# A change to a kernel

A Trainium2 kernel in raw Bass. Each change is traced through the code before it is run; then its result is given, and at the end why.

## The inputs

The reference program's inputs, by name, type and shape:

~~~text
L0_attn_inputs: float32 [4, 1024, 128]
L0_attn_nu_log: float32 [128]
L0_attn_theta_log: float32 [128]
L0_attn_B_re: float32 [128, 128]
L0_attn_B_im: float32 [128, 128]
L0_attn_C_re: float32 [128, 128]
L0_attn_C_im: float32 [128, 128]
L0_attn_D: float32 [128]
L0_attn_gamma_log: float32 [128]
L0_ffn_router_w: float32 [8, 128]
L0_ffn_router_b: float32 [8]
L0_ffn_w1: float32 [8, 1024, 128]
L0_ffn_b1: float32 [8, 1024]
L0_ffn_w2: float32 [8, 128, 512]
L0_ffn_b2: float32 [8, 128]
~~~

## The kernel

This version passes the check below. Parts that the changes do not touch are left out, as marked.

~~~python
from contextlib import ExitStack
import concourse.bass as bass
from concourse import mybir
FP32 = mybir.dt.float32
FP16 = mybir.dt.float16
I32 = mybir.dt.int32
ACT = mybir.ActivationFunctionType
ALU = mybir.AluOpType
AX = mybir.AxisListType.X
P = 128
BATCH, SEQ = 4, 1024
TOK = BATCH * SEQ
GT = SEQ // P
NE, HID, TOPK = 8, 512, 2
HB = HID // P
SLOT = 256
NTILE = TOPK * TOK // SLOT + NE - 1
REG = TOK + SLOT
ROWW = P + 2
WS = 16.0
OUTSIDE = 1 << 20
BIG = 3.0e38
TWO_PI = 6.283185307179586
PI = 3.14159274
LOG2_E, LN2_HIGH, LN2_LOW = 1.4426950408889634, 0.693359375, -2.12194440e-4
TWO_PI_PARTS = (6.28125, 0.0019350051879882812, 3.0199159819e-7)
EPS = 1e-5
BUFS = 2
STEP = 4
PEEL = 6
H0, H1 = 1, 1 + (NTILE - PEEL) // STEP
REST = PEEL + (H1 - H0) * STEP
HALF = SEQ // 2
CHUNK = 4
NC = SEQ // CHUNK
CQ = GT // CHUNK
TURNS = SEQ.bit_length() - 1
def macaron_block(nc, x, nu_log, theta_log, b_re, b_im, c_re_t, c_im_t, d_vec, gamma_log,
                  router_t, router_b, w1_t, b1_t, w2_t, b2, out):
    ctx = ExitStack()
    with ctx:
        def sb(name, shape, dt=FP32):
            return ctx.enter_context(nc.sbuf_tensor(name, shape, dt))
        def sem(name):
            return ctx.enter_context(nc.semaphore(name))
        rows_dram = [nc.dram_tensor(f"rows{f}", [NE * REG + SLOT, ROWW], FP32, kind="Internal").ap() for f in range(2)]
        y_dram = [nc.dram_tensor(f"y{f}", [TOPK * TOK, P], FP32, kind="Internal").ap() for f in range(2)]
        xres = sb("xres", [P, BATCH, GT, P])
        yin = sb("yin", [P, 2, TOPK, GT, P])
        xn = sb("xn", [P, 2, GT, P])
        xnt = sb("xnt", [P, 3, SEQ])
        rows = sb("rows", [P, TOPK, BATCH, GT, ROWW])
        bn = sb("bn", [P, GT, 6])
        mv = sb("mv", [P, 2, GT, 2])
# ... lines 55 to 58 left out
        ident = sb("ident", [P, P])
        ident16 = sb("ident16", [P, P], FP16)
        before = sb("before", [P, P], FP16)
        ones16 = sb("ones16", [P, P], FP16)
        w1h = sb("w1h", [P, NE * 2 * HID], FP16)
        w1l = sb("w1l", [P, NE * 2 * HID], FP16)
# ... lines 65 to 73 left out
        rev_f = sb("rev_f", [P, 2 * NE + NTILE])
        dest_i = sb("dest_i", [P, TOPK, BATCH, GT], I32)
        lg = sb("lg", [P, GT, NE])
        m1 = sb("m1", [P, GT])
# ... lines 78 to 87 left out
        den = sb("den", [P, GT])
        wk = sb("wk", [P, TOPK, GT])
        slotf = sb("slotf", [P, GT, NE])
        slot1 = sb("slot1", [P, GT])
        slot_i = sb("slot_i", [P, TOPK, 2, BATCH, GT], I32)
        cnt = sb("cnt", [P, NE])
        cnt_i = sb("cnt_i", [P, NE], I32)
# ... lines 95 to 101 left out
        toff_i = sb("toff_i", [P, 2, NTILE], I32)
        tex_i = sb("tex_i", [P, 2, NTILE], I32)
        pad_i = sb("pad_i", [P, 2, NE], I32)
        padrow = sb("padrow", [P, 2, ROWW])
        xt = sb("xt", [P, STEP, 2, ROWW])
        dest = sb("dest", [P, STEP, 2], I32)
        weight = sb("weight", [P, STEP, 2])
        xt_t = sb("xt_t", [P, BUFS, 2, SLOT], FP16)
        gate = sb("gate", [P, HB, SLOT])
        act = sb("act", [P, HB, SLOT])
        yout = sb("yout", [P, STEP, 2, P])
        b_pow = sb("b_pow", [P, 2, CHUNK, P])
        bt_pow = sb("bt_pow", [P, 2, CHUNK, P])
        c_pow = sb("c_pow", [P, 2, CHUNK + 1, P])
        k_lag = sb("k_lag", [P, CHUNK, P])
        diag_d = sb("diag_d", [P, P])
        vec = sb("vec", [P, 4])
        lam = sb("lam", [P, 4])
        double = sb("double", [P, TURNS])
        trig = sb("trig", [P, 8, TURNS])
        turns_i = sb("turns_i", [P, TURNS], I32)
        ex = sb("ex", [P, 3, 4])
        ex_i = sb("ex_i", [P, 2, 4], I32)
        radius = sb("radius", [P, 3])
        power = sb("power", [P, 4, CHUNK])
        ctab = sb("ctab", [P, NC])
        stab = sb("stab", [P, NC])
        states = sb("states", [P, 2, 2, NC + 1])
        b2b = yin[0:2, 0, :, :, :].rearrange("p k t d -> p k (t d)")
        b2h = yin[0:2, 1, :, :, :].rearrange("p k t d -> p k (t d)").bitcast(FP16)
        ge_hi, ge_lo = [b[:, :, :].rearrange("p j s -> p (j s)")[:, 0:NTILE * NE].rearrange("p (t e) -> p t e", e=NE)
                        for b in (gate, act)]
        gate_flat, act_flat = [b[:, :, :].rearrange("p j s -> p (j s)") for b in (gate, act)]
        rot = [gate_flat[:, i * NC:(i + 1) * NC] for i in range(4)]
        yre, yim = [act_flat[:, i * NC:(i + 1) * NC] for i in range(2)]
        scaled = [b[:, i * P:(i + 1) * P] for b in (gate_flat, act_flat) for i in range(2 * HID // P)]
        acth = sb("acth", [P, BUFS, HB, SLOT], FP16)
        actl = sb("actl", [P, BUFS, HB, SLOT], FP16)
        bank = [ctx.enter_context(nc.psum_tensor(f"bank{i}", [P, 512], FP32)) for i in range(8)]
        up_ps, y_ps, t_ps = bank[0:4], bank[4:6], bank[6:8]
        rows16 = rows[:, :, :, :, 0:P].bitcast(FP16)
        xt16 = xt[:, :, :, 0:P].bitcast(FP16)
        logit_ps, rank_ps = bank[2], bank[3]
        t16 = [t[:, :].bitcast(FP16) for t in t_ps]
        s_xin = [sem(f"s_xin{g}") for g in range(BATCH)]
        s_small = sem("s_small")
        s_w = [sem(f"s_w{i}") for i in range(2)]
        s_pool = sem("s_pool")
        s_b2 = sem("s_b2")
        s_const = sem("s_const")
        s_ones = sem("s_ones")
        s_wh = sem("s_wh")
        s_wl = sem("s_wl")
        s_b1u = sem("s_b1u")
        s_rstd = sem("s_rstd")
        s_xn = sem("s_xn")
        s_tr = sem("s_tr")
        s_xnt = sem("s_xnt")
        s_hi = sem("s_hi")
        s_low = sem("s_low")
        s_ypair = sem("s_ypair")
        s_logit = sem("s_logit")
        s_lg = sem("s_lg")
        s_dif = sem("s_dif")
        s_edif = sem("s_edif")
        s_oh = sem("s_oh")
        s_rank = sem("s_rank")
        s_slot = sem("s_slot")
        s_sent = sem("s_sent")
        s_cnt = sem("s_cnt")
        s_tab = sem("s_tab")
        s_pad = sem("s_pad")
        s_chain = sem("s_chain")
        s_xt = [sem(f"s_xt{i}") for i in range(STEP)]
        s_t = sem("s_t")
        s_xtt = sem("s_xtt")
        s_dest = sem("s_dest")
        s_bias = [sem(f"s_bias{i}") for i in range(STEP)]
        s_up = [sem(f"s_up{j}") for j in range(HB)]
        s_gate = [sem(f"s_gate{j}") for j in range(HB)]
        s_act = [sem(f"s_act{j}") for j in range(HB)]
        s_acth = [sem(f"s_acth{i}") for i in range(2)]
        s_actl = [sem(f"s_actl{i}") for i in range(2)]
        s_down = sem("s_down")
        s_yout = sem("s_yout")
        s_ygo = sem("s_ygo")
        s_xgo = sem("s_xgo")
        s_ysent = [sem(f"s_ysent{i}") for i in range(STEP)]
        s_yin = [sem(f"s_yin{i}") for i in range(2)]
        s_x1 = sem("s_x1")
        s_x1_pool = sem("s_x1_pool")
        s_row = sem("s_row")
        s_bpow = sem("s_bpow")
        s_btr = sem("s_btr")
        s_bt = sem("s_bt")
        s_bu = sem("s_bu")
        s_bud = sem("s_bud")
        s_prod = sem("s_prod")
        s_cx = sem("s_cx")
        s_x2 = sem("s_x2")
        s_x3 = sem("s_x3")
        s_out = sem("s_out")
        order = [("ffn", 0, g) for g in range(BATCH)]
        order += [("lru", 0, 0), ("lru", 0, 1)]
        for g in range(BATCH):
            order += [("ffn", 1, g)] + ([("lru", 0, g + 2)] if g + 2 < BATCH else [])
        number = {inst: n for n, inst in enumerate(order)}
        def xnt_of(n):
            kind, f, g = order[n]
            return g % 2 if kind == "lru" else 2
        def sent_before(f, tile):
            count = lambda n: (n - tile % STEP + STEP - 1) // STEP
            return f * count(NTILE) + count(tile)
        def added(n):
            if 0 < n < BATCH:
                return s_x1_pool, n
            return s_x1, 1 if n == 0 else n - BATCH + 2
        def wait(eng, semaphore, value):
            if not (isinstance(value, int) and value <= 0):
                eng.wait_ge(semaphore, value)
        def expert_tiles(eng, f, tile):
            def peeled(t):
                tile(t, t, lambda u: f * NTILE + t + u, lambda u, each: each * sent_before(f, t + u))
            for t in range(PEEL):
                peeled(t)
            with eng.Fori(H0, H1) as h:
                made = {}
                def value(step, const):
                    if (step, const) not in made:
                        made[step, const] = eng.snap(h * step + const)
                    return made[step, const]
                for t in range(PEEL, PEEL + STEP):
                    tile(t, value(STEP, t - STEP), lambda u: value(STEP, f * NTILE + t + u - STEP),
                         lambda u, each: value(each, each * (sent_before(f, t + u) - 1)))
            for t in range(REST, NTILE):
                peeled(t)
        block = ctx.enter_context(nc.Block())
        @block.sync
        def _(sp):
            small = [(rwt[:, :], router_t), (rbb[:, :], router_b.partition_broadcast(P)),
                     (b1g[:, :, :], b1_t), (b2b[:, 0, :], b2.partition_broadcast(2)),
                     (b_pow[:, 0, 0, :], b_re), (b_pow[:, 1, 0, :], b_im), (c_pow[:, 0, 0, :], c_re_t), (c_pow[:, 1, 0, :], c_im_t),
                     (vec[:, 0:1], nu_log), (vec[:, 1:2], theta_log), (vec[:, 3:4], d_vec), (vec[:, 2:3], gamma_log)]
            for g in range(BATCH):
                for c in range(2):
                    ts = slice(c * GT // 2, (c + 1) * GT // 2)
                    sp.dma_start(xres[:, g, ts, :], x[g].rearrange("(p t) d -> p t d", p=P)[:, ts, :])\
                        .then_inc(s_xin[g], 16)
                if g == 0:
                    for dst, src in small:
                        sp.dma_start(dst, src).then_inc(s_small, 16)
            for e in range(NE):
                if e >= 2:
                    sp.wait_ge(s_wl, 2 * (e - 1))
                sp.dma_start(wst[:, e % 2, 0:2 * HID], w1_t[:, e, :]).then_inc(s_w[e % 2], 16)
                sp.dma_start(wst[:, e % 2, 2 * HID:], w2_t[:, e, :]).then_inc(s_w[e % 2], 16)
            for f in range(2):
                sp.wait_ge(s_tab, f + 1)
                for e in range(NE):
                    row0 = sp.value_load(pad_i[0:1, f, e:e + 1], min_val=0, max_val=NE * REG - SLOT)
                    sp.dma_start(rows_dram[f][bass.ds(row0, SLOT), :].rearrange("(p r) w -> p r w", r=2),
                                 padrow[:, :, :]).then_inc(s_pad, 16)
                sp.dma_start(rows_dram[f][NE * REG:NE * REG + SLOT, :].rearrange("(p r) w -> p r w", r=2),
                             padrow[:, :, :]).then_inc(s_pad, 16)
                sp.wait_ge(s_sent, 16 * TOPK * BATCH * GT * (f + 1))
                sp.wait_ge(s_pad, 16 * (NE + 1) * (f + 1))
                def load(t, s, n, dma):
                    row0 = sp.value_load(toff_i[0:1, f, bass.ds(s, 1)], min_val=0, max_val=NE * REG)
                    wait(sp, s_t, n(1 - STEP))
                    wait(sp, s_dest, n(1 - STEP))
                    sp.dma_start(xt[:, t % STEP, :, :],
                                 rows_dram[f][bass.ds(row0, SLOT), :].rearrange("(p r) w -> p r w", r=2))\
                        .then_inc(s_xt[t % STEP], 16)
                    expert = sp.value_load(tex_i[0:1, f, bass.ds(s, 1)], min_val=0, max_val=NE - 1)
                    wait(sp, s_act[HB - 1], n(1 - STEP))
                    sp.dma_start(bias[:, t % STEP, :].unsqueeze(1), b1g[:, bass.ds(expert, 1), :])\
                        .then_inc(s_bias[t % STEP], 16)
                sp.wait_ge(s_b1u, 1)
                expert_tiles(sp, f, load)
                for t in range(NTILE - STEP, NTILE):
                    sp.wait_ge(s_ysent[t % STEP], 32 * (sent_before(f, t) + 1))
                for g in range(BATCH):
                    n = f * BATCH + g
                    if n >= 2:
                        sp.wait_ge(*added(n - 2))
                    for k in range(TOPK):
                        sp.dma_start(yin[:, n % 2, k, :, :],
                                     y_dram[f].rearrange("(k b p t) d -> k b p t d", k=TOPK, b=BATCH, p=P)[k, g])\
                            .then_inc(s_yin[n % 2], 16)
            for g in range(BATCH):
                sp.wait_ge(*added(BATCH + g))
                sp.dma_start(out[g].rearrange("(p t) d -> p t d", p=P), xres[:, g, :, :]).then_inc(s_out, 16)
            sp.wait_ge(s_out, 16 * BATCH)
        @block.gpsimd
        def _(pool):
            pool.memset(ident[:, :], 0.0).then_inc(s_pool, 1)
            pool.memset(before[:, :], 1.0).then_inc(s_pool, 1)
            pool.iota(rev_i[:, 0:NE], pattern=[[-1, NE]], base=NE, channel_multiplier=0).then_inc(s_pool, 1)
            pool.iota(rev_i[:, NE:2 * NE], pattern=[[REG, NE]], base=0, channel_multiplier=0).then_inc(s_pool, 1)
            pool.iota(rev_i[:, 2 * NE:], pattern=[[1, NTILE]], base=0, channel_multiplier=0).then_inc(s_pool, 1)
            pool.iota(dest_i[:, :, :, :], pattern=[[TOK, TOPK], [SEQ, BATCH], [1, GT]], base=0,
                      channel_multiplier=GT).then_inc(s_pool, 1)
            pool.wait_ge(s_pool, 2)
            pool.affine_select(out=ident[:, :], in_=ident[:, :], compare_op=ALU.not_equal, fill=1.0, base=0,
                               pattern=[[-1, P]], channel_multiplier=1).then_inc(s_pool, 1)
            pool.affine_select(out=before[:, :], in_=before[:, :], compare_op=ALU.is_gt, fill=0.0, base=0,
                               pattern=[[1, P]], channel_multiplier=-1).then_inc(s_pool, 1)
            pool.memset(ones16[:, :], 1.0).then_inc(s_pool, 1)
            for m in range(TURNS):
                ins = pool.memset(double[:, m:m + 1], float(1 << m))
            ins.then_inc(s_pool, 1)
            def send_rows(f, g):
                pool.wait_ge(s_slot, f * BATCH + g + 1)
                for k in range(TOPK):
                    if k > 0:
                        pool.wait_ge(s_row, f * BATCH + g + 1)
                    for t in range(GT):
                        pool.indirect_dma_start(
                            out=rows_dram[f], out_offset=bass.IndirectOffsetOnAxis(ap=slot_i[:, k, f, g, t:t + 1], axis=0),
                            in_=rows[:, k, g, t, :], in_offset=None).then_inc(s_sent, 16)
            last_row = pool.to_reg(TOPK * TOK - 1)
            def take_meta(t, n, dma):
                pool.wait_ge(s_xt[t % STEP], dma(STEP, 16))
                wait(pool, s_ysent[t % STEP], dma(0, 32))
                pool.sem_inc(s_xgo, 1)
                pool.tensor_copy(dest[:, t % STEP, :], xt[:, t % STEP, :, P])
                pool.tensor_copy(weight[:, t % STEP, :], xt[:, t % STEP, :, P + 1]).then_inc(s_dest, 1)
            def send_y(f, t, n):
                pool.wait_ge(s_yout, n(1))
                pool.sem_inc(s_ygo, 1)
                for r in range(2):
                    pool.indirect_dma_start(
                        out=y_dram[f],
                        out_offset=bass.IndirectOffsetOnAxis(ap=dest[:, t % STEP, r:r + 1], axis=0),
                        in_=yout[:, t % STEP, r, :], in_offset=None, bounds_check=last_row,
                        oob_is_err=False).then_inc(s_ysent[t % STEP], 16)
            def pair_outputs(f, g):
                n = f * BATCH + g
                pool.wait_ge(s_yin[n % 2], 16 * TOPK * (n // 2 + 1))
                pool.tensor_tensor(yin[:, n % 2, 0, :, :], yin[:, n % 2, 0, :, :], yin[:, n % 2, 1, :, :],
                                   ALU.add).then_inc(s_ypair, 1)
            def add_outputs(f, g):
                n = f * BATCH + g
                pool.wait_ge(s_ypair, n + 1)
                pool.tensor_tensor(xres[:, g, :, :], xres[:, g, :, :], yin[:, n % 2, 0, :, :], ALU.add)\
                    .then_inc(s_x1_pool, 1)
            for f in range(2):
                for g in range(BATCH):
                    send_rows(f, g)
                take_meta(0, lambda u: f * NTILE + u, lambda u, each: each * sent_before(f, u))
                def tile(t, s, n, dma):
                    if t + 1 < NTILE:
                        take_meta(t + 1, lambda u: n(u + 1), lambda u, each: dma(u + 1, each))
                    send_y(f, t, n)
                expert_tiles(pool, f, tile)
                for g in range(BATCH):
                    pair_outputs(f, g)
                    if f == 0 and g > 0:
                        add_outputs(f, g)
        @block.scalar
        def _(act_e):
            def normalise(n):
                kind, f, g = order[n]
                act_e.wait_ge(s_rstd, n + 1)
                if n >= 2:
                    act_e.wait_ge(s_tr, 2 * (n - 1))
                    kind2, f2, g2 = order[n - 2]
                    if kind2 == "ffn":
                        act_e.wait_ge(s_low, f2 * BATCH + g2 + 1)
                for t in range(GT):
                    ins = nc.scalar.activation(xn[:, n % 2, t, :], xres[:, g, t, :], ACT.Identity,
                                               scale=rstd[:, n % 2, t:t + 1], bias=shift[:, n % 2, t:t + 1])
                    if t % 4 == 3:
                        ins.then_inc(s_xn, 1)
            def transposed(n):
                kind, f, g = order[n]
                if kind == "ffn" and f * BATCH + g > 0:
                    act_e.wait_ge(s_logit, f * BATCH + g)
                if kind == "lru" and g >= 2:
                    act_e.wait_ge(s_cx, 2 * (g - 1))
                for c in range(2):
                    act_e.wait_ge(s_tr, 2 * n + c + 1)
                    nc.scalar.copy(xnt[:, xnt_of(n), c * HALF:(c + 1) * HALF], t_ps[c][:, :]).then_inc(s_xnt, 1)
            def high_part(f, g):
                n = number["ffn", f, g]
                act_e.wait_ge(s_xn, 2 * n + 2)
                if f > 0:
                    act_e.wait_ge(s_sent, 16 * TOPK * BATCH * GT)
                nc.scalar.copy(rows16[:, 0, g, :, 0:P], xn[:, n % 2, :, :]).then_inc(s_hi, 1)
            def rows_of(f, g):
                normalise(number["ffn", f, g])
                transposed(number["ffn", f, g])
                high_part(f, g)
            def table_for(function, n):
                nc.scalar.activation(unused[:, n:n + 1], ones8[:, 0:1], function)
            def second_row(f, g):
                act_e.wait_ge(s_low, f * BATCH + g + 1)
                nc.scalar.copy(rows16[:, 1, g, :, :], rows16[:, 0, g, :, :]).then_inc(s_row, 1)
            def exp_dif(f, g):
                q = f * BATCH + g
                act_e.wait_ge(s_dif, q + 1)
                nc.scalar.activation(edif[:, q % 2, :], dif[:, q % 2, :], ACT.Exp).then_inc(s_edif, 1)
            def weight_high(e):
                act_e.wait_ge(s_w[e % 2], 32 * (e // 2 + 1))
                nc.scalar.mul(w1h[:, e * 2 * HID:(e + 1) * 2 * HID], wst[:, e % 2, 0:2 * HID], WS).then_inc(s_wh, 1)
                nc.scalar.mul(w2h[:, e * HB * P:(e + 1) * HB * P], wst[:, e % 2, 2 * HID:], WS).then_inc(s_wh, 1)
            act_e.wait_ge(s_ones, 1)
            table_for(ACT.Exp, 0)
            rows_of(0, 0)
            for g in range(BATCH):
                if g + 1 < BATCH:
                    rows_of(0, g + 1)
                exp_dif(0, g)
                second_row(0, g)
                for e in (2 * g, 2 * g + 1):
                    weight_high(e)
            nc.scalar.mul(b2b[:, 1, :], b2b[:, 0, :], WS * WS).then_inc(s_b2, 1)
            act_e.wait_ge(s_b2, 1)
            nc.scalar.copy(b2h[:, 0, 0:NE * P], b2b[:, 1, :]).then_inc(s_b2, 1)
            act_e.wait_ge(s_b2, 2)
            nc.scalar.mul(b2h[:, 1, 0:NE * P], b2h[:, 0, 0:NE * P], ident[0:2, 0:1]).then_inc(s_b2, 1)
            def gates(t, j, n):
                act_e.wait_ge(s_up[j], n(1))
                nc.scalar.activation(gate[:, j, :], up_ps[j][:, 0:SLOT], ACT.Silu, scale=1.0 / WS,
                                     bias=bias[:, t % STEP, j:j + 1]).then_inc(s_gate[j], 1)
            def act_high(t, half, n):
                act_e.wait_ge(s_act[2 * half + 1], n(1))
                if half == 0:
                    wait(act_e, s_down, n(1 - BUFS))
                nc.scalar.copy(acth[:, t % BUFS, 2 * half:2 * half + 2, :],
                               act[:, 2 * half:2 * half + 2, :]).then_inc(s_acth[half], 1)
            def weighted(t, n, dma):
                act_e.wait_ge(s_dest, n(1))
                wait(act_e, s_ysent[t % STEP], dma(0, 32))
                act_e.wait_ge(s_down, n(1))
                for r in range(2):
                    ins = nc.scalar.mul(yout[:, t % STEP, r, :], y_ps[t % BUFS][:, r * P:(r + 1) * P],
                                        weight[:, t % STEP, r:r + 1])
                ins.then_inc(s_yout, 1)
            def tile(t, s, n, dma):
                act_e.wait_ge(s_bias[t % STEP], dma(STEP, 16))
                gates(t, 0, n)
                gates(t, 1, n)
                gates(t, 2, n)
                act_high(t, 0, n)
                gates(t, 3, n)
                act_high(t, 1, n)
                if t >= 1:
                    weighted(t - 1, lambda u: n(u - 1), lambda u, each: dma(u - 1, each))
            for f in range(2):
                if f > 0:
                    table_for(ACT.Exp, 2)
                    for i in range(2):
                        act_e.wait_ge(s_btr, i + 1)
                        nc.scalar.copy(bt_pow[:, i, :, :].rearrange("p k d -> p (k d)"), y_ps[i][:, :]).then_inc(s_bt, 1)
                    act_e.wait_ge(s_btr, 3)
                    nc.scalar.copy(k_lag[:, :, :].rearrange("p k d -> p (k d)"), up_ps[3][:, :]).then_inc(s_bt, 1)
                    for g in range(2):
                        normalise(number["lru", 0, g])
# ... lines 461 to 474 left out
        def _(dve):
            count = [0]
            def link(ins):
                count[0] += 1
                ins.then_inc(s_chain, 1)
                dve.wait_ge(s_chain, count[0])
            V = nc.vector
            def over_e(a):
                return a.unsqueeze(2).to_broadcast([P, GT, NE])
            def over_t(a):
                return a.unsqueeze(1).to_broadcast([P, GT, NE])
            V.memset(ones8[:, :], 1.0).then_inc(s_ones, 1)
            V.memset(seen[:, :, 0, :], 0.0)
            link(V.memset(padrow[:, :, :], 0.0))
            link(V.memset(padrow[:, :, P:P + 1], float(OUTSIDE)))
            dve.wait_ge(s_pool, 9)
            V.tensor_copy(ident16[:, :], ident[:, :]).then_inc(s_const, 1)
            link(V.tensor_copy(rev_f[:, :], rev_i[:, :]))
            for k in range(TOPK):
                for g in range(BATCH):
                    ins = V.tensor_copy(rows[:, k, g, :, P:P + 1],
                                        dest_i[:, k, g, :].unsqueeze(2))
            link(ins)
            def measure(n):
                kind, f, g = order[n]
                for t in range(GT):
                    ins = V.bn_stats(bn[:, t, :], xres[:, g, t, :])
                link(ins)
                for t in range(GT):
                    ins = V.bn_aggr(mv[:, n % 2, t, :], bn[:, t, :])
                link(ins)
# ... lines 506 to 521 left out
            def statistics(n):
                measure(n)
                scales(n, 1)
            def row_parts(f, g):
                n = number["ffn", f, g]
                dve.wait_ge(s_hi, f * BATCH + g + 1)
                V.tensor_tensor(rows16[:, 0, g, :, P:2 * P], xn[:, n % 2, :, :], rows16[:, 0, g, :, 0:P],
                                ALU.subtract).then_inc(s_low, 1)
            def pick(o, m):
                link(V.tensor_reduce(m[:, :], lg[:, :, :], AX, ALU.max))
                link(V.tensor_tensor(tmp8[:, :, :], lg[:, :, :], over_e(m[:, :]), ALU.is_ge))
                link(V.tensor_tensor(tmp8[:, :, :], tmp8[:, :, :], over_t(rev_f[:, 0:NE]), ALU.mult))
                link(V.tensor_reduce(rr[:, :], tmp8[:, :, :], AX, ALU.max))
                link(V.tensor_tensor(o[:, :, :], tmp8[:, :, :], over_e(rr[:, :]), ALU.is_equal))
            def choose(f, g):
                q = f * BATCH + g
                dve.wait_ge(s_logit, q + 1)
                link(V.tensor_tensor(lg[:, :, :], logit_ps[:, 0:GT * NE].rearrange("p (t e) -> p t e", e=NE),
                                     over_t(rbb[:, :]), ALU.add))
                pick(oh1, m1)
# ... lines 542 to 550 left out
            def weights_and_slots(f, g):
# ... lines 552 to 555 left out
                link(V.tensor_tensor(wk[:, 1, :], wk[:, 0, :], edif[:, q % 2, :], ALU.mult))
                for k in range(TOPK):
                    link(V.tensor_copy(rows[:, k, g, :, P + 1:P + 2], wk[:, k, :].unsqueeze(2)))
                dve.wait_ge(s_rank, q + 1)
                link(V.tensor_tensor(slotf[:, :, :], rank_ps[:, 0:GT * NE].rearrange("p (t e) -> p t e", e=NE),
# ... lines 561 to 568 left out
            def tile_table(f):
# ... lines 570 to 577 left out
                def grid(a):
                    return a.unsqueeze(1).to_broadcast([P, NTILE, NE])
                link(V.tensor_tensor(ge_hi[:, :, :], tiles.unsqueeze(2).to_broadcast([P, NTILE, NE]),
                                     grid(upto[:, :]), ALU.is_ge))
                link(V.tensor_reduce(tex[:, :], ge_hi[:, :, :], AX, ALU.add))
                link(V.tensor_tensor(ntile[:, :], upto[:, :], ntile[:, :], ALU.subtract))
                link(V.tensor_tensor(ge_lo[:, :, :], tiles.unsqueeze(2).to_broadcast([P, NTILE, NE]),
                                     grid(ntile[:, :]), ALU.is_ge))
                link(V.tensor_tensor(ge_lo[:, :, :], ge_lo[:, :, :], ge_hi[:, :, :], ALU.subtract))
# ... lines 587 to 598 left out
            def weight_low(e):
                for i, (hi, lo, a, b) in enumerate(((w1h, w1l, 0, 2 * HID), (w2h, w2l, 2 * HID, 2 * HID + HB * P))):
                    w = b - a
                    dve.wait_ge(s_wh, 2 * e + i + 1)
                    V.scalar_tensor_tensor(lo[:, e * w:(e + 1) * w], wst[:, e % 2, a:b], WS, hi[:, e * w:(e + 1) * w],
                                           ALU.mult, ALU.subtract).then_inc(s_wl, 1)
            def horner(acc, z, coefficients):
                link(V.tensor_scalar(acc, z, coefficients[0], None, ALU.mult))
                for c in coefficients[1:-1]:
                    link(V.scalar_tensor_tensor(acc, acc, c, z, ALU.add, ALU.mult))
                link(V.tensor_scalar(acc, acc, coefficients[-1], None, ALU.add))
# ... lines 610 to 625 left out
            def magnitudes():
                exponential(lam[:, 0:3], vec[:, 0:3], 3)
                link(V.tensor_scalar(lam[:, 0:1], lam[:, 0:1], -1.0, None, ALU.mult))
                exponential(radius[:, 0:1], lam[:, 0:1], 1)
                link(V.tensor_tensor(radius[:, 1:2], radius[:, 0:1], radius[:, 0:1], ALU.mult))
                link(V.tensor_tensor(radius[:, 2:3], radius[:, 1:2], radius[:, 1:2], ALU.mult))
                V.tensor_scalar(diag_d[:, :], ident[:, :], vec[:, 3:4], None, ALU.mult)
                for i in range(2):
                    V.tensor_scalar(b_pow[:, i, 0, :], b_pow[:, i, 0, :], lam[:, 2:3], None, ALU.mult)
                V.memset(states[:, :, :, 0:1], 0.0)
                link(V.tensor_scalar(c_pow[:, 1, 0, :], c_pow[:, 1, 0, :], -1.0, None, ALU.mult))
            def turns_of_angle():
                dve.wait_ge(s_pool, 10)
                link(V.tensor_scalar(angle, double[:, :], lam[:, 1:2], None, ALU.mult))
                link(V.tensor_scalar(turns_i[:, :], angle, 1.0 / TWO_PI, None, ALU.mult))
# ... lines 641 to 694 left out
            def turn_tables():
                V.memset(ctab[:, 0:1], 1.0)
                link(V.memset(stab[:, 0:1], 0.0))
                for m in range(NC.bit_length() - 1):
                    n, a = 1 << m, m + CHUNK.bit_length() - 1
                    c_n, s_n = c_all[:, a:a + 1], s_all[:, a:a + 1]
                    V.tensor_scalar(rot[0][:, 0:n], stab[:, 0:n], s_n, None, ALU.mult)
                    link(V.tensor_scalar(rot[1][:, 0:n], ctab[:, 0:n], s_n, None, ALU.mult))
                    V.scalar_tensor_tensor(ctab[:, n:2 * n], ctab[:, 0:n], c_n, rot[0][:, 0:n],
                                           ALU.mult, ALU.subtract)
                    link(V.scalar_tensor_tensor(stab[:, n:2 * n], stab[:, 0:n], c_n, rot[1][:, 0:n],
                                                ALU.mult, ALU.add))
            def add_outputs(f, g):
                n = f * BATCH + g
                if f == 0 and g > 0:
                    dve.wait_ge(*added(n))
                    return
                dve.wait_ge(s_ypair, n + 1)
                V.tensor_tensor(xres[:, g, :, :], xres[:, g, :, :], yin[:, n % 2, 0, :, :], ALU.add).then_inc(s_x1, 1)
                dve.wait_ge(*added(n))
            def recurrence(g):
                dve.wait_ge(s_bu, g + 1)
                w_re, w_im = [ps[:, 0:NC].rearrange("n (q p) -> n p q", q=CQ) for ps in up_ps[0:2]]
                by_chunk = lambda a: a.rearrange("n (p q) -> n p q", q=CQ)
                V.tensor_tensor(by_chunk(rot[0]), by_chunk(ctab[:, :]), w_re, ALU.mult)
                V.tensor_tensor(by_chunk(rot[1]), by_chunk(stab[:, :]), w_im, ALU.mult)
                V.tensor_tensor(by_chunk(rot[2]), by_chunk(ctab[:, :]), w_im, ALU.mult)
                V.tensor_tensor(by_chunk(rot[3]), by_chunk(stab[:, :]), w_re, ALU.mult).then_inc(s_bud, 1)
                dve.wait_ge(s_bud, g + 1)
                V.tensor_tensor(rot[0], rot[0], rot[1], ALU.add)
                link(V.tensor_tensor(rot[2], rot[2], rot[3], ALU.subtract))
                decay = radius[:, 2:3].to_broadcast([P, NC])
                V.tensor_tensor_scan(yre, decay, rot[0], 0.0, ALU.mult, ALU.add)
                link(V.tensor_tensor_scan(yim, decay, rot[2], 0.0, ALU.mult, ALU.add))
# ... lines 729 to 736 left out
            def add_recurrence(g):
                for c in range(2):
                    dve.wait_ge(s_cx, 2 * g + c + 1)
                    sl = xres[:, g, 4 * c:4 * c + 4, :].rearrange("p t d -> p (t d)")
                    ins = V.tensor_tensor(sl, sl, y_ps[c][:, :], ALU.add)
                ins.then_inc(s_x2, 1)
                dve.wait_ge(s_x2, g + 1)
            def first_statistics(g):
                dve.wait_ge(s_xin[g], 32)
                statistics(g)
# ... lines 747 to 755 left out
                    weight_low(2 * g - 2)
                weights_and_slots(0, g)
                if g > 0:
                    weight_low(2 * g - 1)
            tile_table(0)
            for e in (NE - 2, NE - 1):
                weight_low(e)
            dve.wait_ge(s_b2, 3)
            link(V.tensor_tensor(b2b[:, 0, :], b2b[:, 1, :], b2h[:, 0, 0:NE * P], ALU.subtract))
            V.scalar_tensor_tensor(b2p[:, :], b2b[:, 0, :], ident[0:2, 1:2], b2h[:, 1, 0:NE * P],
                                   ALU.mult, ALU.add).then_inc(s_b2, 1)
            magnitudes()
            turns_of_angle()
            def take_tile(t, n):
                dve.wait_ge(s_t, n(1))
                V.tensor_copy(xt_t[:, t % BUFS, :, :].rearrange("p a s -> p (a s)"),
                              t16[t % BUFS][:, 0:2 * SLOT]).then_inc(s_xtt, 1)
            def activate(t, j, n):
                wait(dve, s_actl[j // 2], n(0))
                dve.wait_ge(s_gate[j], n(1))
                V.scalar_tensor_tensor(act[:, j, :], up_ps[j][:, SLOT:], bias[:, t % STEP, HB + j:HB + j + 1],
                                       gate[:, j, :], ALU.add, ALU.mult).then_inc(s_act[j], 1)
            def act_low(t, half, n):
                dve.wait_ge(s_acth[half], n(1))
                h2 = slice(2 * half, 2 * half + 2)
                V.tensor_tensor(actl[:, t % BUFS, h2, :], act[:, h2, :], acth[:, t % BUFS, h2, :],
                                ALU.subtract).then_inc(s_actl[half], 1)
            def tile(t, s, n, dma):
                if t < NTILE - 1:
                    take_tile(t + 1, lambda u: n(u + 1))
                for j in range(3):
                    activate(t, j, n)
                act_low(t, 0, n)
                activate(t, 3, n)
                act_low(t, 1, n)
            for f in range(2):
                if f > 0:
                    power_matrices()
                    turn_tables()
                    for g in range(2):
                        add_outputs(0, g)
                        statistics(number["lru", 0, g])
                    add_outputs(0, 2)
                    measure(number["lru", 0, 2])
                    recurrence(0)
                    for g in range(BATCH):
                        ffn = number["ffn", 1, g]
                        add_recurrence(g)
                        measure(ffn)
                        scales(ffn, 2 if g + 2 < BATCH else 1)
                        if 0 < g < BATCH - 1:
                            weights_and_slots(1, g - 1)
                        if g + 1 < BATCH:
                            recurrence(g + 1)
                        if g == 0:
                            add_outputs(0, 3)
                            measure(number["lru", 0, 3])
                        row_parts(1, g)
                        choose(1, g)
                        if g >= BATCH - 2:
                            weights_and_slots(1, g)
                    tile_table(1)
                take_tile(0, lambda u: f * NTILE + u)
                expert_tiles(dve, f, tile)
            for g in range(BATCH):
                add_outputs(1, g)
        @block.tensor
        def _(pe):
            T = nc.tensor
            def transpose_rows(n):
                for c in range(2):
                    pe.wait_ge(s_xn, 2 * n + c + 1)
                    if n >= 1:
                        pe.wait_ge(s_xnt, 2 * (n - 1) + c + 1)
                    for j in range(4):
                        ins = T.transpose(t_ps[c][:, j * P:(j + 1) * P], xn[:, n % 2, 4 * c + j, :], ident[:, :])
                    ins.then_inc(s_tr, 1)
            def logits(f, g):
                n, q = number["ffn", f, g], f * BATCH + g
                pe.wait_ge(s_xnt, 2 * n + 2)
                if q >= 1:
                    pe.wait_ge(s_oh, q)
                for t in range(GT):
                    ins = T.matmul(logit_ps[:, t * NE:(t + 1) * NE], xnt[:, 2, t * P:(t + 1) * P], rwt[:, :],
                                   start=True, stop=True)
                ins.then_inc(s_logit, 1)
            def rank(f, g):
                q = f * BATCH + g
                pe.wait_ge(s_oh, q + 1)
                if q >= 1:
                    pe.wait_ge(s_slot, q)
                ranks = rank_ps[:, 0:GT * NE].rearrange("p (t e) -> p t e", e=NE)
                T.matmul(ranks, before[:, :], oh[:, q % 2, :, :], start=True, stop=False)
                for t in range(GT - 1):
                    m = GT - 1 - t
                    T.matmul(ranks[:, t + 1:, :], ones16[:, :],
                             oh[:, q % 2, t, :].unsqueeze(1).to_broadcast([P, m, NE]), start=False, stop=False)
                T.matmul(ranks, ones16[:, :], seen[:, f, g, :].unsqueeze(1).to_broadcast([P, GT, NE]),
                         start=False, stop=True).then_inc(s_rank, 1)
                if g == BATCH - 1:
                    pe.wait_ge(s_lg, q + 1)
                    pe.wait_ge(s_slot, q + 1)
                    T.matmul(rank_ps[:, 128:128 + NE], ones16[:, :], seen[:, f, BATCH, :],
                             start=True, stop=True).then_inc(s_cnt, 1)
            pe.wait_ge(s_const, 1)
            transpose_rows(0)
            pe.wait_ge(s_small, 16 * 12)
            for g in range(BATCH):
                logits(0, g)
                if g + 1 < BATCH:
                    transpose_rows(g + 1)
                rank(0, g)
            def lru_matrices():
                pe.wait_ge(s_bpow, 1)
                pe.wait_ge(s_yout, NTILE)
                for i in range(2):
                    for k in range(CHUNK):
                        ins = T.transpose(y_ps[i][:, k * P:(k + 1) * P], b_pow[:, i, k, :], ident[:, :])
                    ins.then_inc(s_btr, 1)
                for k in range(CHUNK):
                    o = up_ps[3][:, k * P:(k + 1) * P]
                    if k == 0:
                        T.matmul(o, ident[:, :], diag_d[:, :], start=True, stop=False)
                    T.matmul(o, b_pow[:, 0, 0, :], c_pow[:, 0, k, :], start=(k > 0), stop=False)
                    ins = T.matmul(o, b_pow[:, 1, 0, :], c_pow[:, 1, k, :], start=False, stop=True)
                ins.then_inc(s_btr, 1)
            def bu(g):
                n = number["lru", 0, g]
                pe.wait_ge(s_xnt, 2 * n + 2)
                if g > 0:
                    pe.wait_ge(s_bud, g)
                tokens = xnt[:, xnt_of(n), :].rearrange("d (q j p) -> d j q p", q=CQ, j=CHUNK)
                for i in range(2):
                    for j in range(CHUNK):
                        ins = T.matmul(up_ps[i][:, 0:NC], bt_pow[:, i, CHUNK - 1 - j, :], tokens[:, j, :, :],
                                       start=(j == 0), stop=(j == CHUNK - 1))
                ins.then_inc(s_bu, 1)
            def cx(g, from_tokens):
                if from_tokens and g > 0:
                    pe.wait_ge(s_x2, g)
                if not from_tokens:
                    pe.wait_ge(s_prod, g + 1)
                for q in range(CQ):
                    for j in range(CHUNK):
                        o = y_ps[q][:, j * P:(j + 1) * P]
                        if from_tokens:
                            for i in range(j + 1):
                                t = q * CHUNK + i
                                T.matmul(o, xnt[:, g % 2, t * P:(t + 1) * P], k_lag[:, j - i, :],
                                         start=(j == 0 and i == 0), stop=False)
                        else:
                            for i in range(2):
                                ins = T.matmul(o, states[:, g % 2, i, q:q + CQ * (P - 1) + 1:CQ],
                                               c_pow[:, i, j + 1, :], start=False,
                                               stop=(j == CHUNK - 1 and i == 1))
                    if not from_tokens:
                        ins.then_inc(s_cx, 1)
            def transpose_tile(t, n, landed):
                pe.wait_ge(s_xt[t % STEP], landed)
                for a in range(2):
                    for r in range(2):
                        ins = T.transpose(t16[t % BUFS][:, (2 * a + r) * P:(2 * a + r + 1) * P],
                                          xt16[:, t % STEP, r, a * P:(a + 1) * P], ident16[:, :])
                ins.then_inc(s_t, 1)
            def expert_of(f, s):
                return nc.values_load(tex_i[0:1, f, bass.ds(s, 1)], engines=[mybir.EngineType.PE], min_val=0,
                                      max_val=NE - 1,
                                      skip_runtime_bounds_check_because="VectorE made the table's experts: "
                                      "0 .. NE, and at most NE - 1")
            def up(e_reg, t, n):
                for j in range(HB):
                    for half in range(2):
                        at = pe.snap(e_reg * (2 * HID) + (half * HID + j * P))
                        if t == 0 and j == 0 and half == 0:
                            pe.wait_ge(s_xtt, n(1))
                        if half == 0:
                            wait(pe, s_act[j], n(0))
                        o = up_ps[j][:, half * SLOT:(half + 1) * SLOT]
                        T.matmul(o, w1h[:, bass.ds(at, P)], xt_t[:, t % BUFS, 0, :], start=True, stop=False)
                        T.matmul(o, w1h[:, bass.ds(at, P)], xt_t[:, t % BUFS, 1, :], start=False, stop=False)
                        ins = T.matmul(o, w1l[:, bass.ds(at, P)], xt_t[:, t % BUFS, 0, :], start=False, stop=True)
                    ins.then_inc(s_up[j], 1)
            def down(e_reg, t, n):
                at = [pe.snap(e_reg * (HB * P) + c * P) for c in range(HB)]
                bias_at = pe.snap(e_reg * P)
                pe.wait_ge(s_actl[1], n(1))
                for r in range(2):
                    o = y_ps[t % BUFS][:, r * P:(r + 1) * P]
                    rs = slice(r * P, (r + 1) * P)
                    T.matmul(o, ones16[0:2, :], b2p[:, bass.ds(bias_at, P)], start=True, stop=False)
                    for c in range(HB):
                        T.matmul(o, acth[:, t % BUFS, c, rs], w2h[:, bass.ds(at[c], P)], start=False, stop=False)
                        T.matmul(o, acth[:, t % BUFS, c, rs], w2l[:, bass.ds(at[c], P)], start=False, stop=False)
                        ins = T.matmul(o, actl[:, t % BUFS, c, rs], w2h[:, bass.ds(at[c], P)], start=False,
                                       stop=(c == HB - 1))
                ins.then_inc(s_down, 1)
            def tile(f, t, s, n, dma, kept):
                if t < NTILE - 1:
                    transpose_tile(t + 1, lambda u: n(u + 1), dma(1 + STEP, 16))
                e_reg = expert_of(f, s)
                up(e_reg, t, n)
                if t >= 1:
                    last = kept["expert"] if t - 1 in kept else expert_of(f, s - 1)
                    down(last, t - 1, lambda u: n(u - 1))
                kept.clear()
                kept[t] = True
                kept["expert"] = e_reg
            for f in range(2):
                b = f * NTILE
                if f > 0:
                    lru_matrices()
                    transpose_rows(number["lru", 0, 0])
                    pe.wait_ge(s_bt, 2)
                    bu(0)
                    transpose_rows(number["lru", 0, 1])
                    pe.wait_ge(s_bt, 3)
                    cx(0, True)
                    cx(0, False)
                    for g in range(BATCH):
                        if g + 1 < BATCH:
                            bu(g + 1)
                            cx(g + 1, True)
                        transpose_rows(number["ffn", 1, g])
                        logits(1, g)
                        if g + 2 < BATCH:
                            transpose_rows(number["lru", 0, g + 2])
                        if g + 1 < BATCH:
                            cx(g + 1, False)
                        rank(1, g)
                else:
                    pe.wait_ge(s_wl, 2 * NE)
                    pe.wait_ge(s_b2, 4)
                pe.wait_ge(s_tab, f + 1)
                transpose_tile(0, lambda u: b + u, 16 * (sent_before(f, 0) + 1))
                kept = {}
                def run(t, s, n, dma):
                    if t in (PEEL, REST):
                        kept.clear()
                    tile(f, t, s, n, dma, kept)
                expert_tiles(pe, f, run)
                down(expert_of(f, NTILE - 1), NTILE - 1, lambda u: b + NTILE - 1 + u)
def _laid_out(inputs):
    import numpy as np
    a = {k.replace("L0_", ""): np.asarray(v) for k, v in inputs.items()}
    col = lambda v: v.reshape(P, 1)
    row = lambda v: v.reshape(-1)
    return [
        ("x", a["attn_inputs"]), ("nu_log", col(a["attn_nu_log"])), ("theta_log", col(a["attn_theta_log"])),
        ("b_re", a["attn_B_re"]), ("b_im", a["attn_B_im"]),
        ("c_re_t", a["attn_C_re"].T), ("c_im_t", a["attn_C_im"].T),
        ("d_vec", col(a["attn_D"])), ("gamma_log", col(a["attn_gamma_log"])),
        ("router_t", a["ffn_router_w"].T), ("router_b", row(a["ffn_router_b"])),
        ("w1_t", a["ffn_w1"].transpose(2, 0, 1)),
        ("b1_t", a["ffn_b1"].reshape(NE, 2 * HB, P).transpose(2, 0, 1)),
        ("w2_t", a["ffn_w2"].reshape(NE, P, HB, P).transpose(3, 0, 2, 1).reshape(P, NE, HB * P)),
        ("b2", row(a["ffn_b2"])),
    ]
def kernel(**inputs):
    import numpy as np
    import concourse.bacc as bacc
    from concourse import mybir as mb
    from concourse.bass_utils import run_bass_kernel_spmd
    nc = bacc.Bacc("TRN2", target_bir_lowering=False, num_devices=1)
    arrays, args = {}, []
    for name, a in _laid_out(inputs):
        a = np.ascontiguousarray(a)
        arrays[f"in_{name}"] = a
        args.append(nc.dram_tensor(f"in_{name}", a.shape, mb.dt.from_np(a.dtype), kind="ExternalInput").ap())
    args.append(nc.dram_tensor("out_0", (BATCH, SEQ, P), mb.dt.float32, kind="ExternalOutput").ap())
    macaron_block(nc, *args)
    result = run_bass_kernel_spmd(nc, [arrays], core_ids=[0])
    return result.results[0]["out_0"]
~~~

## The check

Each version is built for the chip and then run in the instruction-level simulator with its race detector on. The run must end, and the outputs must be finite and agree with the reference within bounds. A version can fail by a data race, a semaphore race, a deadlock, NaN or inf, wrong values, a read of memory that it has not written, or a refusal by the build. The simulator fills memory that was never written with NaN and refuses most reads of bytes that still belong to an earlier tile.

## Change 1, to the kernel above

~~~diff
--- before.py
+++ after.py
@@ -168,6 +168,7 @@
         s_rank = sem("s_rank")
         s_slot = sem("s_slot")
         s_sent = sem("s_sent")
+        s_late = sem("s_late")
         s_cnt = sem("s_cnt")
         s_tab = sem("s_tab")
         s_pad = sem("s_pad")
@@ -348,6 +349,7 @@
             for f in range(2):
                 for g in range(BATCH):
                     send_rows(f, g)
+                pool.sem_inc(s_late, 1)
                 take_meta(0, lambda u: f * NTILE + u, lambda u, each: each * sent_before(f, u))
                 def tile(t, s, n, dma):
                     if t + 1 < NTILE:
@@ -822,6 +824,10 @@
         @block.tensor
         def _(pe):
             T = nc.tensor
+            def wake(bank, n):
+                for _ in range(n):
+                    T.matmul(bank[:, :], ident16[:, :], ones16[:, :].unsqueeze(1).to_broadcast([P, 4, P]),
+                             start=True, stop=True)
             def transpose_rows(n):
                 for c in range(2):
                     pe.wait_ge(s_xn, 2 * n + c + 1)
@@ -858,6 +864,8 @@
                     T.matmul(rank_ps[:, 128:128 + NE], ones16[:, :], seen[:, f, BATCH, :],
                              start=True, stop=True).then_inc(s_cnt, 1)
             pe.wait_ge(s_const, 1)
+            pe.wait_ge(s_pool, 9)
+            wake(y_ps[0], 20)
             transpose_rows(0)
             pe.wait_ge(s_small, 16 * 12)
             for g in range(BATCH):
@@ -964,6 +972,8 @@
                 b = f * NTILE
                 if f > 0:
                     lru_matrices()
+                    pe.wait_ge(s_x1, 1)
+                    wake(logit_ps, 14)
                     transpose_rows(number["lru", 0, 0])
                     pe.wait_ge(s_bt, 2)
                     bu(0)
@@ -975,6 +985,9 @@
                         if g + 1 < BATCH:
                             bu(g + 1)
                             cx(g + 1, True)
+                        if g == BATCH - 1:
+                            pe.wait_ge(s_bud, BATCH)
+                            wake(up_ps[1], 18)
                         transpose_rows(number["ffn", 1, g])
                         logits(1, g)
                         if g + 2 < BATCH:
@@ -986,6 +999,8 @@
                     pe.wait_ge(s_wl, 2 * NE)
                     pe.wait_ge(s_b2, 4)
                 pe.wait_ge(s_tab, f + 1)
+                pe.wait_ge(s_late, f + 1)
+                wake(y_ps[1], 20)
                 transpose_tile(0, lambda u: b + u, 16 * (sent_before(f, 0) + 1))
                 kept = {}
                 def run(t, s, n, dma):
~~~

### Trace

**Step 1. The diff, hunk by hunk.**
- Hunk 1: one new semaphore, `s_late`.
- Hunk 2: Pool runs `pool.sem_inc(s_late, 1)` after its four `send_rows(f, g)`, once per f.
- Hunk 3: `wake(bank, n)` issues n matmuls into a whole bank. Stationary is `ident16`, moving is `ones16` broadcast to [128, 4, 128], with start and stop both True.
- Hunk 4: PE waits `s_pool` 9, then 20 matmuls into `y_ps[0]` (bank 4).
- Hunk 5: f = 1, after `lru_matrices()`: wait `s_x1` 1, then 14 matmuls into `logit_ps` (bank 2, also `up_ps[2]`).
- Hunk 6: at g = 3 of f = 1: wait `s_bud` 4, then 18 matmuls into `up_ps[1]` (bank 1).
- Hunk 7: both f: wait `s_late` f + 1, then 20 matmuls into `y_ps[1]` (bank 5).

**Step 2. Is the new matmul legal?** Both inputs are FP16 in SBUF over 128 partitions. Output is 512 fp32 columns, 2048 bytes, exactly one bank, and the moving stream is 4 * 128 = 512. The output is 2-D and the moving operand 3-D, as in `bu`, where `up_ps[i][:, 0:NC]` takes `tokens[:, j, :, :]`. A zero step inside a moving operand already occurs in `rank`. The Trainium skill's PSUM page limits a matmul output to one bank of 512 fp32, and this meets it. The parameter `bank` only hides the list inside `wake`. A count of the printed semaphores gives 83, now 84, below the 256 on the core, of which some are reserved.

**Step 3. Who writes the inputs before the first read?** `ident16` is written by VectorE with `.then_inc(s_const, 1)`, and PE waits `s_const` 1. Pool's increments are memset 1, 2, iotas 3 to 6, selects 7 and 8, `ones16` 9, `double` 10. Value 9 therefore means `ones16` is written, and VectorE had already waited for 9 before making `ident16`. Nothing printed writes either tile later, so the uses at f = 1 read the same bytes. The products are ones, so no NaN arises.

**Step 4. First wake, bank 4.** Does anyone use bank 4 at this point? Transposes use banks 6 and 7, logits bank 2, ranks bank 3. Bank 4's first other use is `down(…, 0, …)`, issued by PE itself, whose first matmul is `start=True` and covers each 128-column output. The second group, r = 1, again starts with True, while group 0 has finished. The ones left by `wake` are therefore overwritten, and `weighted` reads only columns 0 to 255 after `s_down`.

**Step 5. `s_late` at f = 0 and f = 1.** Could PE stop here for ever? At f = 0 Pool needs `s_slot` 1 to 4 and `s_row` 1 to 4. Those need logits and ranks 0 to 3, all issued by PE earlier. At f = 1 it needs both up to 8; PE has issued `rank(1, 3)` before the wait. The old code already required as much: `transpose_tile(0, …)` waits for `s_xt[0]`, and SP starts that load only after `s_sent` reaches 16 * 2 * 4 * 8 * (f + 1), which is every row send. The new wait adds no dependency that was not present. Only Pool increments `s_late`, in program order, to 1 and 2, with no clear; it protects no data, so a sequencer-issued increment is harmless here.

**Step 6. Wake into bank 5.** At f = 0 nothing has used it. At f = 1 bank 5 was written by `cx(3, …)` and read by VectorE in `add_recurrence(3)`. VectorE then runs `choose(1, 3)`, and PE waited `s_oh` 8 in `rank(1, 3)` before reaching here. `choose` is partly left out, but `s_oh` is what feeds `rank`, and the FFN statistics feeding `s_xnt` also come after that read. ACT's reads of bank 5 were the f = 0 `weighted` calls, covered by `s_yout` at `NTILE`, and the `bt_pow` copy, covered by `s_bt` 2. No accumulation group is open: `cx(3, False)` ended with stop. The next user is `down` for tile 1, with `start=True`.

**Step 7. `s_x1` 1 and bank 2.** Increment 1 is VectorE's `add_outputs(0, 0)`. It stands after `power_matrices()` and `turn_tables()`; the former is partly unseen. Could this form a cycle? The following `transpose_rows(number["lru", 0, 0])` waits for `s_xn`. That needs `normalise`, which needs the statistics VectorE makes after this same add. PE thus already had to wait for a later event at this very point, with the same PE work issued before it. The `s_ypair` chain needs `s_yin` and f = 0 outputs, all fed by earlier PE work. No cycle.

Who last read bank 2? ACT `gates(30, 2)` and VectorE `activate(30, 2)`, with `NTILE` = 32 + 7 = 39 correcting the last index: it is tile 38. ACT's read precedes the `s_yout` 39 increment in its FIFO. VectorE's read precedes `act_low(38, 1)`, whose `s_actl[1]` PE waited for in the last `down`. Both reads are finished. ACT's copy of `k_lag` may run meanwhile, but reads bank 3, and the `bt_pow` copies read banks 4 and 5. The PSUM page's collision rule concerns the same bank and quadrant, so these do not meet. `logits(1, 0)` comes next on PE and starts each group anew.

**Step 8. `s_bud` 4 and bank 1.** `bu(3)` is issued in the g = 2 turn. VectorE's `recurrence(3)` reads banks 0 and 1 with four instructions, the fourth incrementing `s_bud` to 4. In the same g = 2 turn PE ran `cx(3, False)`, which waits `s_prod` 4, later in that recurrence. So the new wait is already met and cannot block. Reads of bank 1 precede the increment in VectorE's FIFO; `bu` relied on the same counter for reuse. `recurrence` is partly left out, so its unseen tail is not judged beyond that. ACT reads bank 1 next in `gates(0, 1)` of f = 1, after `s_up[1]` 40. The first `up` there restarts both halves with `start=True`. Clearing written-bits over bank 1 touches no open group, since the `bu` groups stopped.

**Step 9. Weighing.** Every added wait is implied by one PE already had to meet, and every bank is idle and later restarted. The riskiest access is the write of `up_ps[1]` after `recurrence(3)`, closed by `pe.wait_ge(s_bud, BATCH)`. The next riskiest is bank 2 after the f = 0 tiles, closed by the `s_actl[1]` and `s_yout` waits. The forecast is that the version passes with unchanged outputs.

Verdict before the run: it passes the check (chance of passing: 95 in 100).

### Result

The version passed the check.

## Why change 1 passed

A near version failed with a semaphore race:

~~~text
SemaphoreRace: PE (I-4664) waits for semaphore $128 s_sent >= 960, which can be met by Pool (I-1202) (incremented it to 16), Pool (I-1205) (incremented it to 32), Pool (I-1208) (incremented it to 48), Pool (I-1211) (incremented it to 64), Pool (I-1214) (incremented it to 80), Pool (I-1217) (incremented it to 96), Pool (I-1220) (incremented it to 112), Pool (I-1223) (incremented it to 128), Pool (I-1227) (incremented it to 144), Pool (I-1230) (incremented it to 160), Pool (I-1233) (incremented it to 176), Pool (I-1236) (incremented it to 192), Pool (I-1239) (incremented it to 208), Pool (I-1242) (incremented it to 224), Pool (I-1245) (incremented it to 240), Pool (I-1248) (incremented it to 2 [cut]
~~~

From that version to this one:

~~~diff
--- before.py
+++ after.py
@@ -169,4 +169,5 @@
         s_slot = sem("s_slot")
         s_sent = sem("s_sent")
+        s_late = sem("s_late")
         s_cnt = sem("s_cnt")
         s_tab = sem("s_tab")
@@ -349,4 +350,5 @@
                 for g in range(BATCH):
                     send_rows(f, g)
+                pool.sem_inc(s_late, 1)
                 take_meta(0, lambda u: f * NTILE + u, lambda u, each: each * sent_before(f, u))
                 def tile(t, s, n, dma):
@@ -998,5 +1000,5 @@
                     pe.wait_ge(s_b2, 4)
                 pe.wait_ge(s_tab, f + 1)
-                pe.wait_ge(s_sent, 16 * (TOPK * BATCH * GT * (f + 1) - 4))
+                pe.wait_ge(s_late, f + 1)
                 wake(y_ps[1], 20)
                 transpose_tile(0, lambda u: b + u, 16 * (sent_before(f, 0) + 1))
~~~

The riskiest choice is the signal that times the last `wake(y_ps[1], 20)`. `pool.sem_inc(s_late, 1)` runs once per `f`, from Pool alone, so `pe.wait_ge(s_late, f + 1)` has exactly one increment that can meet it. The second increment comes only after the f = 0 tiles, which need PE past its first wait.

The near version waited for `s_sent >= 960`: 16 * (2 * 4 * 8 - 4), that is 60 of the 64 indirect DMAs at f = 0. The message lists many Pool increments that can meet it. Each DMA adds 16 when its own data lands, and the skill's DMA page states that nothing orders DMAs across the 16 engines. Any 60 could make up the count. SP's wait for 1024 has no such choice, since all 64 must land. The rule comes from the message, backed by that page.

No data hangs on `s_late`. PE's later `transpose_tile(0, ...)` still waits for `s_xt[0]`, whose load follows SP's full `s_sent` wait. The junk written to banks 4, 2, 1 and 5 meets no open group. `pe.wait_ge(s_bud, BATCH)` follows VectorE's four reads of banks 0 and 1, and each later group starts with a `start=True` matmul.

On a chip. No chip run of this version is shown, and a pass in the simulator leaves that open.

The trace in hindsight. The forecast was right. Step 5 decided it: only Pool increments `s_late`, in program order, to 1 and 2, and SP's full wait of 16 * 2 * 4 * 8 * (f + 1), 1024 at f = 0, already stood in front of the load. It did not ask why a partial count on `s_sent` would be unsafe, which is the near version's fault.

Step 7 is false in "ACT `gates(30, 2)` and VectorE `activate(30, 2)`": the last tile is 38, as the same step then states. Steps 6, 7 and 8 lean on partly left-out code: `choose`, `power_matrices` and the tail of `recurrence`, where `s_prod` is raised. The pass settles for the checker that none of the added waits deadlocks and that it finds no race and no wrong value; the check does not name PSUM bank collisions.

To carry over. When a wait is added only for timing, check that every increment it does not count is ordered after the wait or after the increments it counts; a threshold a few DMAs short of those in flight together can be met by different sets of completions.
